# A change to a kernel

A Trainium2 kernel in Tile for eight cores. Each change is traced through the code before it is run; then its result is given, and at the end why.

## The inputs

From the reference program:

~~~python
kernel_name = 'mk_adj_preln_d1_adj_256_38f256'
_drawn_inputs = setup_float32
def setup_float32(seed: int = 0):
    np.random.seed(seed)
    _w = jnp.asarray
    def _rec_inputs():
        import jax
        import jax.numpy as jnp
        _gk = jax.random.key(0)
        x = -0.0005207 + 1.001 * jax.random.normal(jax.random.fold_in(_gk, 1), (8192, 256), jnp.float32)
        _w = (1.0 + jnp.arange(8192, dtype=jnp.float32)) ** -0.5
        _w = _w / _w.mean()
        _pij = jnp.clip(0.000488281 * _w[:, None] * _w[None, :], 0.0, 1.0)
        _a = jax.random.uniform(jax.random.fold_in(_gk, 2), (8192, 8192)) < _pij
        _a = jnp.logical_or(_a, jnp.eye(8192, dtype=bool))
        _af = _a.astype(jnp.float32)
        adj = _af
        return x, adj
    x, adj = _rec_inputs()
    def _L0_gnn_setup():
        import jax, jax.numpy as jnp
        import numpy as np
        N = 8192
        F = 256
        NEG_INF = -9000000000000000.0
        ALPHA = 0.2
        THRESH = 1e-06
        key = jax.random.key(0)
        k1, k2, k3, k4 = jax.random.split(key, 4)
        x = jax.random.normal(k1, (N, F), jnp.float32)
        h0 = jax.random.normal(k2, (N, F), jnp.float32)
        limit = float(np.sqrt(6.0 / (2 * F + 1)) * 1.414)
        a = jax.random.uniform(k3, (2 * F, 1), jnp.float32, -limit, limit)
        temp = jnp.zeros((5,), jnp.float32)
        adj = jax.random.bernoulli(k4, 0.005, (N, N)).astype(jnp.float32)
        adj = jnp.maximum(adj, jnp.eye(N, dtype=jnp.float32))
        return {'x': x, 'h0': h0, 'a': a, 'temp': temp, 'adj': adj, 'l': 1}
    _L0_gnn_all = _L0_gnn_setup()
    _L0_gnn_in = {k: v for k, v in _L0_gnn_all.items() if k in ('h0', 'a', 'temp', )}
    del _L0_gnn_all
    return {
        "x": x,
        "adj": adj,
        "L0_gnn_h0": _L0_gnn_in["h0"],
        "L0_gnn_a": _L0_gnn_in["a"],
        "L0_gnn_temp": _L0_gnn_in["temp"],
    }
def setup_float32(seed=0):
    import zlib
    import numpy as np
    out = dict(_drawn_inputs(seed))
    spreads = {'L0_gnn_temp': (0.0, 0.8)}
    factors = {}
    for name, (base, spread) in spreads.items():
        noise = np.random.default_rng([zlib.crc32(name.encode()), seed]).standard_normal(out[name].shape)
        drawn = base * np.exp(spread * noise) if base else spread * noise
        out[name] = jnp.asarray(drawn.astype(out[name].dtype))
    for name, factor in factors.items():
        out[name] = (out[name] * factor).astype(out[name].dtype)
    return out
def setup_inputs():
    return {k: jnp.asarray(v).astype(jnp.bfloat16) for k, v in setup_float32(0).items()}
~~~

## The kernel

This version passes the check below.

~~~python
from contextlib import ExitStack
import numpy as np
import ml_dtypes
from concourse import mybir
BF = mybir.dt.bfloat16
F32 = mybir.dt.float32
A = mybir.AluOpType
AF = mybir.ActivationFunctionType
NA = 3
THRESH = 1e-6
EPS = 1e-5
PSL = 384
def input_shard_spec():
    c8 = ("core_a", "core_b", "hbm")
    return {"adj": (c8, None), "x": (c8, None), "L0_gnn_h0": (c8, None)}
def kernel(tc, ins, outs):
    nc = tc.nc
    ET = mybir.EngineType
    adj, x, h0 = ins["adj"], ins["x"], ins["L0_gnn_h0"]
    a_in, temp = ins["L0_gnn_a"], ins["L0_gnn_temp"]
    out = outs[0]
    groups = [list(range(8))]
    p = np.arange(128)
    ident_d = nc.inline_tensor(np.eye(128).astype(ml_dtypes.bfloat16), name="c_ident")
    jm = np.zeros((128, 132), np.float32)
    jm[:, :128] = (p[:, None] % 32 == p[None, :] % 32)
    jm[:, 128:] = (p[:, None] // 32 == np.arange(4)[None, :])
    jm_d = nc.inline_tensor(jm, name="c_jm")
    adjv = adj.rearrange("(qi pb ii par) (R q c) -> par pb q ii qi R c", qi=4, pb=4, ii=32, par=2, R=8, q=4)
    def rows(t):
        return t.rearrange("(q pb jj par) f -> q jj pb (par f)", q=4, pb=4, jj=32, par=2)
    xv, h0v = rows(x), rows(h0)
    outv = out.rearrange("(R q pb jj par) f -> par pb q jj R f", R=8, q=4, pb=4, jj=32, par=2)
    xs = ExitStack()
    with tc.sbuf_pool(name="p0", bufs=1) as p0, tc.sbuf_pool(name="pw", bufs=1) as pw, tc.sbuf_pool(name="pm", bufs=1) as pm:
        hm = p0.tile([128, 8, 258], BF, name="hm")
        featA = p0.tile([128, 8, NA, 256], BF, name="featA")
        sm = p0.tile([128, 64], F32, name="sm")
        coe, Ds, invD = sm[:, 0:5], sm[:, 8:16], sm[:, 16:24]
        c2p, hc1, k0, nc3, gam = (sm[:, i:i + 1] for i in range(24, 29))
        c1c = sm[:, 1:2]
        kap, fs = sm[:, 32:40], sm[:, 40:48]
        DT = p0.tile([128, 8, 2], F32, name="DT")
        D2 = p0.tile([128, 8, 8], BF, name="D2")
        ucol = p0.tile([128, 8, 4], F32, name="ucol")
        c32 = p0.tile([128, 4], F32, name="c32")
        ft = p0.tile([128, 256], BF, name="ft")
        zz = p0.tile([128, 8, 5], F32, name="zz")
        Wt = [pw.tile([128, 32, 128, 2], BF, name=f"W{b}", offset=b * 16384) for b in range(8)]
        hoff = 6 * 16384
        O_ST, O_MX, O_H = 0, 12288, 20480 + 2048
        O_R = O_H + 33024
        O_MXD = O_R + 4096
        def ht(shape, dt, name, off):
            return pw.tile(shape, dt, name=name, offset=hoff + off)
        h_all = pm.tile([128, 8, 8, 258], BF, name="h_all", offset=O_H)
        r_row = pm.tile([128, 8, 256], BF, name="r_row", offset=O_R)
        rr = r_row[:].rearrange("p R c -> p (R c)")
        with tc.psum_pool(name="acc", bufs=2) as accp, tc.psum_pool(name="s2p", bufs=2) as s2p:
            with tc.collective(replica_groups=groups, shared_outs=[r_row[:], h_all[:], featA[:]], sems=6) as c1:
                order = tc.manual_schedule(engines={ET.PE, ET.DVE, ET.Activation, ET.Pool, ET.SP})
                order.__enter__()
                xt = ht([128, 4, 2, 256], BF, "xt", 0)
                for q in range(4):
                    eng = nc.sync if q % 2 == 0 else nc.scalar
                    eng.dma_start(out=xt[32 * q:32 * q + 32].rearrange("p pb par f -> p pb (par f)"), in_=xv[q])
                ident = ht([128, 128], BF, "ident", 12288)
                nc.gpsimd.dma_start(ident[:], ident_d[:])
                jt = ht([128, 132], F32, "jt", 12288 + 256)
                nc.gpsimd.dma_start(jt[:], jm_d[:])
                a_sb = ht([128, 4], BF, "a_sb", 13120)
                nc.gpsimd.dma_start(a_sb[:], a_in.rearrange("(w p) o -> p (w o)", w=4, p=128))
                tb = ht([128, 5], BF, "tb", 13152)
                nc.gpsimd.dma_start(tb[:], temp[:].partition_broadcast(128))
                nc.vector.memset(c32[:, 0:1], 1.0 / 32)
                nc.vector.memset(c32[:, 1:2], EPS)
                h = ht([128, 8, 256], BF, "h", 4096)
                stats = ht([128, 8, 6], F32, "stats", 13184)
                mv = ht([128, 8, 2], F32, "mv", 13376)
                rstd = ht([128, 8], F32, "rstd", 13440)
                nmr = ht([128, 8], F32, "nmr", 13472)
                sd = ht([128, 8], F32, "sd", 14336)
                nc.scalar.activation(sd[:, 0:1], c32[:, 1:2], AF.Sqrt)
                hT = ht([128, 2, 8, 128], BF, "hT", 8192)
                with tc.psum_pool(name="hps", bufs=1) as hps:
                    tps = [hps.tile([128, 8, 128], BF, name=f"tp{fc}") for fc in range(2)]
                    def stat(hh):
                        ks = slice(4 * hh, 4 * hh + 4)
                        for k in range(4 * hh, 4 * hh + 4):
                            nc.vector.bn_stats(stats[:, k], xt[:, k % 4, k // 4])
                            if k > 4 * hh:
                                nc.vector.bn_aggr(mv[:, k - 1], stats[:, k - 1])
                        nc.vector.bn_aggr(mv[:, k], stats[:, k])
                        nc.scalar.activation(sd[:, ks], mv[:, ks, 1], AF.Sqrt, bias=c32[:, 1:2])
                    def inv(hh):
                        ks = slice(4 * hh, 4 * hh + 4)
                        nc.vector.reciprocal(rstd[:, ks], sd[:, ks])
                        nc.vector.scalar_tensor_tensor(nmr[:, ks], mv[:, ks, 0], -1.0, rstd[:, ks], A.mult, A.mult)
                    def relu_act(k):
                        nc.scalar.activation(h[:, k], xt[:, k % 4, k // 4], AF.Relu, scale=rstd[:, k:k + 1], bias=nmr[:, k:k + 1])
                    def relu_ts(eng, k):
                        eng.tensor_scalar(h[:, k], xt[:, k % 4, k // 4], mv[:, k, 0:1], rstd[:, k:k + 1], A.subtract, A.mult)
                        eng.tensor_scalar(h[:, k], h[:, k], 0.0, None, A.max)
                    def flip_h(hh, order):
                        for k in order:
                            for fc in range(2):
                                nc.tensor.transpose(tps[hh][:, 4 * fc + k], h[:, 4 * hh + k, fc * 128:(fc + 1) * 128], ident[:])
                    stat(0)
                    nc.vector.bn_stats(stats[:, 4], xt[:, 0, 1])
                    inv(0)
                    for k in range(3):
                        relu_act(k)
                    relu_ts(nc.gpsimd, 3)
                    flip_h(0, range(4))
                    for k in range(5, 8):
                        nc.vector.bn_stats(stats[:, k], xt[:, k % 4, k // 4])
                        nc.vector.bn_aggr(mv[:, k - 1], stats[:, k - 1])
                    nc.vector.bn_aggr(mv[:, 7], stats[:, 7])
                    nc.scalar.activation(sd[:, 4:8], mv[:, 4:8, 1], AF.Sqrt, bias=c32[:, 1:2])
                    nc.scalar.activation(c32[:, 2:3], c32[:, 1:2], AF.Exp)
                    inv(1)
                    for k in range(4, 8):
                        relu_ts(nc.vector, k)
                        if k == 5:
                            nc.vector.tensor_copy(hT[:, 0, 0:4], tps[0][:, 0:4])
                            nc.scalar.copy(hT[:, 1, 0:4], tps[0][:, 4:8])
                    flip_h(1, range(4))
                    nc.vector.tensor_copy(hT[:, 0, 4:8], tps[1][:, 0:4])
                    nc.scalar.copy(hT[:, 1, 4:8], tps[1][:, 4:8])
                    rps = hps.tile([128, 256], F32, name="rps")
                    fu = hps.tile([128, 48], F32, name="fu")
                    hTq = hT[:].rearrange("f c (par pb) (q jj) -> f c q pb jj par", par=2, q=4)
                    for q in range(4):
                        for fc in range(2):
                            nc.tensor.matmul(
                                rps[32 * q:32 * q + 32, :],
                                a_sb[:, 2 + fc:3 + fc].broadcast_to([128, 32]),
                                hTq[:, fc, q],
                                start=(fc == 0), stop=(fc == 1),
                            )
                    rmine = ht([128, 256], BF, "rmine", 13504)
                    nc.scalar.activation(rmine[:], rps[:], AF.Exp, scale=0.8)
                    c1.remote_dma_broadcast_einops(r_row[:], rmine[:], remote_sem=c1.sems[0], repeat="R p c -> S p R c")
                    c1.wait_inc(c1.sems[0], 16, acquire=[r_row[:]])
                    fps = fu[:, 0:16].rearrange("p (k w) -> p k w", w=2)
                    for k in range(8):
                        for fc in range(2):
                            nc.tensor.matmul(fps[:, k], hT[:, fc, k], a_sb[:, fc::2], start=(fc == 0), stop=(fc == 1))
                    fsb = ht([128, 8, 2], F32, "fsb", 14016)
                    nc.vector.tensor_copy(fsb[:], fps)
                    D = Ds
                    nc.scalar.activation(D, fsb[:, :, 1], AF.Exp, scale=0.2)
                    f2q = ht([128, 8, 2], F32, "f2q", 14272)
                    nc.vector.tensor_tensor(f2q[:], fsb[:], fsb[:], A.mult)
                    mk = ht([128, 8, 4], F32, "mk", 14080)
                    nc.vector.tensor_tensor(
                        mk[:], fsb[:, :, 0:1].broadcast_to([128, 8, 4]),
                        jt[:, 128:132].unsqueeze(1).broadcast_to([128, 8, 4]), A.mult,
                    )
                    nc.vector.tensor_tensor(hm[:, :, 257], f2q[:, :, 0], f2q[:, :, 1], A.max)
                    nc.vector.tensor_copy(hm[:, :, 256], D)
                    ups = fu[:, 16:48]
                    nc.tensor.matmul(ups, jt[:, 0:128], mk[:].rearrange("p a b -> p (a b)"), start=True, stop=True)
                    for k in range(8):
                        if k % 3 == 1:
                            nc.scalar.activation(hm[:, k, 0:256], h[:, k], AF.Copy, scale=D[:, k:k + 1])
                            if k == 4:
                                nc.scalar.activation(ucol[:].rearrange("p a b -> p (a b)"), ups, AF.Exp, scale=-0.8)
                        else:
                            nc.vector.tensor_scalar(hm[:, k, 0:256], h[:, k], D[:, k:k + 1], None, A.mult)
                    for hh in range(4):
                        c1.remote_dma_broadcast_einops(
                            h_all[:, :, 2 * hh:2 * hh + 2], hm[:, 2 * hh:2 * hh + 2],
                            remote_sem=c1.sems[1 + hh], repeat="R p k f -> S p R k f",
                        )
                        c1.wait_inc(c1.sems[1 + hh], 16, acquire=[h_all[:, :, 2 * hh:2 * hh + 2]])
                    nc.scalar.activation(invD, fsb[:, :, 1], AF.Exp, scale=-0.2)
                    nc.scalar.activation(coe, tb[:], AF.Exp, scale=-1.0)
                    nc.vector.tensor_scalar(coe, coe, 1.0, None, A.add)
                    nc.vector.reciprocal(coe, coe)
                    c0c, c2c, c3c = sm[:, 0:1], sm[:, 2:3], sm[:, 3:4]
                    nc.vector.tensor_scalar(c2p, c2c, -1.0, 1.0, A.mult, A.add)
                    nc.vector.tensor_scalar(hc1, c1c, 0.5, None, A.mult)
                    nc.vector.tensor_scalar(nc3, c3c, -1.0, None, A.mult)
                    omc1 = sm[:, 29:30]
                    nc.vector.tensor_scalar(omc1, c1c, -1.0, 1.0, A.mult, A.add)
                    nc.vector.tensor_tensor(k0, omc1, c0c, A.mult)
                    nc.vector.tensor_tensor(gam, omc1, k0, A.subtract)
                    nc.vector.tensor_scalar(DT[:, :, 0], D, THRESH, None, A.mult)
                    nc.vector.tensor_scalar(DT[:, :, 1], D, -THRESH, None, A.mult)
                nc.scalar.activation(D2[:], h_all[:, :, :, 256], AF.Square)
                ph2p = xs.enter_context(tc.psum_pool(name="ph2", bufs=1))
                accs, s2s, cnt, sqq = {}, {}, {}, {}
                Wf = [W[:].rearrange("p k i t -> p k (i t)").bitcast(F32) for W in Wt]
                def load(b, g):
                    n = 4 * b + g
                    if b < 6:
                        k = n % 7
                    elif b == 6:
                        k = (3, 0, 1, 2)[g]
                    else:
                        k = (4, 5, 6, 4)[g]
                    if k < 4:
                        st = pw.tile([128, 2048], BF, name=f"sw{k}", offset=7 * 16384 + 4096 * k)
                    else:
                        st = pm.tile([128, 2048], BF, name=f"st{k - 4}", offset=O_ST + 4096 * (k - 4))
                    for q in range(4):
                        nc.sync.dma_start(out=st[32 * q:32 * q + 32].rearrange("p (R c) -> p R c", R=8), in_=adjv[b // 4, b % 4, q][:, g])
                    return st
                def make_mx(b, g, name, off, lo=0, hi=2048):
                    mx = pm.tile([128, hi - lo], BF, name=name, offset=off)
                    nc.vector.tensor_scalar(mx[:], rr[:, lo:hi], ucol[:, b, g:g + 1], None, A.max)
                    return mx
                def flip(b, g, st, lo=0, hi=2048):
                    nc.vector.transpose(
                        Wf[b][:, lo // 64:hi // 64, 32 * g:32 * g + 32],
                        st[:, lo:hi].bitcast(F32).rearrange("p (k j) -> p k j", j=32),
                    )
                pend, early = [], []
                def begin(b, half):
                    gd, gp = (0, 1) if half == 0 else (2, 3)
                    st_d, st_p = load(b, gd), load(b, gp)
                    i = half if b < 5 else 0
                    mxp = make_mx(b, gp, f"mxp{i}", O_MX + 4096 * i)
                    nc.gpsimd.tensor_tensor(st_p[:], st_p[:], mxp[:], A.mult)
                    return [(b, gd, st_d), (b, gp, st_p)]
                def produce(b, half, mid=None):
                    cur = early.pop() if early else begin(b, half)
                    _, gd, st_d = cur[0]
                    cut = 2048 - PSL
                    old = list(pend)
                    pend.clear()
                    if mid:
                        mid()
                    if old:
                        flip(*old[0])
                    mxd = make_mx(b, gd, "mxd", O_MXD)
                    if old:
                        flip(*old[1])
                    nc.gpsimd.tensor_tensor(st_d[:, cut:], st_d[:, cut:], mxd[:, cut:], A.mult)
                    nc.vector.tensor_tensor(st_d[:, 0:cut], st_d[:, 0:cut], mxd[:, 0:cut], A.mult)
                    pend.extend(cur)
                def produce0():
                    H = 1024
                    sts = {g: load(0, g) for g in (1, 0, 3, 2)}
                    mx = {g: pm.tile([128, 2048], BF, name=n, offset=o) for g, n, o in ((1, "mxp0", O_MX), (3, "mxp1", O_MX + 4096))}
                    mxd = pm.tile([128, 2048], BF, name="mxd", offset=O_MXD)
                    def ts(dst, g, lo):
                        nc.vector.tensor_scalar(dst, rr[:, lo:lo + H], ucol[:, 0, g:g + 1], None, A.max)
                    def tt(eng, m, g, lo):
                        eng.tensor_tensor(sts[g][:, lo:lo + H], sts[g][:, lo:lo + H], m, A.mult)
                    for g in (1, 3):
                        ts(mx[g][:, 0:H], g, 0)
                        tt(nc.gpsimd, mx[g][:, 0:H], g, 0)
                    for lo in (0, H):
                        for n, g in enumerate((0, 2)):
                            ts(mxd[:, n * H:n * H + H], g, lo)
                        for n, g in enumerate((0, 2)):
                            tt(nc.vector, mxd[:, n * H:n * H + H], g, lo)
                        if lo == 0:
                            for g in (1, 3):
                                ts(mx[g][:, H:], g, H)
                                tt(nc.gpsimd, mx[g][:, H:], g, H)
                        for g in (0, 2):
                            flip(0, g, sts[g], lo, lo + H)
                        if lo:
                            early.append(begin(1, 0))
                        for g in (1, 3):
                            flip(0, g, sts[g], lo, lo + H)
                def acc_todo(b, c):
                    if b == 0:
                        pairs = [(R, par) for hh in range(2) for par in range(2) for R in range(4 * hh, 4 * hh + 4)][2 * c:2 * c + 2]
                    else:
                        pairs = [(c, 0), (c, 1)]
                    return [(R, par, pb) for R, par in pairs for pb in range(4)]
                def acc_mm(b, R, par, pb):
                    n = cnt[b] = cnt.get(b, -1) + 1
                    nc.tensor.matmul(
                        accs[b][:], Wt[b][:, 4 * R + pb, :, par], h_all[:, R, 4 * par + pb, 0:257],
                        start=(n == 0), stop=(n == 63),
                    )
                def square(b, r0, nr, i):
                    if b in (5, 6):
                        sq = pm.tile([128, 4 * nr, 128, 2], BF, name=f"sqs{i}", offset=O_MX + 4096 + 2048 * i)
                    elif b == 7:
                        sq = pm.tile([128, 4 * nr, 128, 2], BF, name=f"sqe{i}", offset=8192 * i)
                    else:
                        sq = ht([128, 4 * nr, 128, 2], BF, f"sq{i}", 8192 * i)
                    nc.scalar.activation(sq[:], Wt[b][:, 4 * r0:4 * r0 + 4 * nr], AF.Square)
                    return sq
                def s2_mm(b, R, par, pb):
                    nr = 1 if b in (5, 6) else 4
                    r0 = R // nr * nr
                    nc.tensor.matmul(
                        s2s[b][:, 0:1], sqq[b, r0][:, 4 * (R - r0) + pb, :, par], D2[:, R, 4 * par + pb:4 * par + pb + 1],
                        start=(R + par + pb == 0), stop=(R == 7 and par == 1 and pb == 3),
                    )
                todo = {}
                def at(c, fn, *args):
                    todo.setdefault(c, []).append((fn, args))
                def do_square(b, r0, nr, i):
                    sqq[b, r0] = square(b, r0, nr, i)
                def start_block(b):
                    accs[b] = accp.tile([128, 257], F32, name="acc")
                    s2s[b] = s2p.tile([128, 4], F32, name="s2")
                LAG = 4
                for b in range(8):
                    at(8 * b, start_block, b)
                    if b in (5, 6):
                        for r in range(8):
                            at(8 * b + max(r - 3 + LAG + 1, 0), do_square, b, r, 1, r % 3)
                    else:
                        at(8 * b, do_square, b, 0, 4, 0)
                        at(8 * b + 5, do_square, b, 4, 4, 1)
                def stream(lo, hi, fill=None):
                    for c in range(lo, hi):
                        for fn, args in todo.pop(c, []):
                            fn(*args)
                        main = [(acc_mm, (c // 8,) + t) for t in acc_todo(c // 8, c % 8)] if c < 64 else [next(fill) for _ in range(8)]
                        e = c - LAG
                        side = [(s2_mm, (e // 8, e % 8, par, pb)) for par in range(2) for pb in range(4)] if 0 <= e < 64 else []
                        for k, (fn, args) in enumerate(main):
                            fn(*args)
                            if side:
                                side[k][0](*side[k][1])
                def epi_a(b):
                    acc = accs[b]
                    zr, S2n, cD, tm, zD = (zz[:, b, i:i + 1] for i in range(5))
                    nc.vector.reciprocal(zr, acc[:, 256:257])
                    nc.vector.tensor_tensor(zD, zr, Ds[:, b:b + 1], A.mult)
                    nc.scalar.activation(ft[:], acc[:, 0:256], AF.Copy, scale=zD)
                def epi_b(b):
                    zr, S2n, cD, tm, zD = (zz[:, b, i:i + 1] for i in range(5))
                    hb = hm[:, b, 0:256]
                    nc.vector.tensor_scalar(S2n, s2s[b][:, 0:1], zr, zr, A.mult, A.mult)
                    nc.vector.tensor_scalar(cD, S2n, -0.5, c2p, A.mult, A.add)
                    if b == 7:
                        nc.vector.tensor_scalar(hb, hb, cD, None, A.mult)
                    else:
                        nc.scalar.activation(hb, hb, AF.Copy, scale=cD)
                def epilogue2(b):
                    zr, S2n, cD, tm, zD = (zz[:, b, i:i + 1] for i in range(5))
                    hb = hm[:, b, 0:256]
                    nc.vector.tensor_tensor(ft[:], ft[:], hb, A.add)
                    nc.vector.tensor_scalar(hb, ft[:], DT[:, b, 0:1], DT[:, b, 1:2], A.min, A.max)
                    nc.vector.tensor_tensor(hb, ft[:], hb, A.subtract)
                    nc.scalar.activation(tm, S2n, AF.Identity, scale=hc1, bias=k0)
                    nc.scalar.activation(kap[:, b:b + 1], tm, AF.Copy, scale=invD[:, b:b + 1])
                    nc.scalar.activation(tm, tm, AF.Identity, scale=nc3, bias=c1c)
                    nc.scalar.activation(fs[:, b:b + 1], tm, AF.Copy, scale=zr)
                for b in range(9):
                    if b == 0:
                        produce0()
                        continue
                    if b < 8:
                        produce(b, 0)
                    else:
                        for it in pend:
                            flip(*it)
                    if b >= 1:
                        stream(8 * b - 8, 8 * b - 4)
                    if b >= 3:
                        epilogue2(b - 3)
                        if b - 3 == NA - 1:
                            c1.remote_dma_broadcast_einops(featA[:], hm[:, 0:NA, 0:256], remote_sem=c1.sems[5], repeat="R p k f -> S p R k f")
                            c1.wait_inc(c1.sems[5], 16, acquire=[featA[:]])
                    if b < 8:
                        produce(b, 1, (lambda: epi_a(b - 2)) if b >= 2 else None)
                    else:
                        epi_a(6)
                    if b >= 1:
                        stream(8 * b - 4, 8 * b)
                    if b >= 2:
                        epi_b(b - 2)
                ph2 = [ph2p.tile([128, 2, 256], F32, name=f"ph{i}") for i in range(4)]
                def a_mm(b, R, k):
                    nc.tensor.matmul(
                        ph2[b % 4][:, b // 4], Wt[b][:, 4 * R + k % 4, :, k // 4], featA[:, R, k],
                        start=(R == 0 and k == 0 and b < 4), stop=False, skip_group_check=True,
                    )
                fill = iter([(a_mm, (b, R, k)) for b in range(8) for R in range(8) for k in range(NA)])
                stream(64, 64 + LAG, fill)
                for fn, args in fill:
                    fn(*args)
                epilogue2(6)
                epi_a(7)
                epi_b(7)
                epilogue2(7)
                order.__exit__(None, None, None)
            NB = 8 - NA
            featB = pm.tile([128, 8, NB, 256], BF, name="featB", offset=0)
            with tc.collective(replica_groups=groups, shared_outs=[featB[:]], sems=1) as c2:
                c2.remote_dma_broadcast_einops(featB[:], hm[:, NA:8, 0:256], remote_sem=c2.sems[0], repeat="R p k f -> S p R k f")
                c2.wait_inc(c2.sems[0], 16, acquire=[featB[:]])
            og = [pm.tile([128, 8, 256], BF, name=f"og{b}", offset=O_H + 4096 * b) for b in range(7)]
            og7 = [pm.tile([128, 8, 128], BF, name=f"og7{n}", offset=O_H + 7 * 4096 + 2048 * n) for n in range(2)]
            base = pm.tile([128, 4, 2, 256], BF, name="base", offset=O_R)
            h0t = pm.tile([128, 4, 2, 256], BF, name="h0t", offset=O_MXD)
            for q in range(4):
                nc.sync.dma_start(out=base[32 * q:32 * q + 32].rearrange("p pb par f -> p pb (par f)"), in_=xv[q])
                nc.sync.dma_start(out=h0t[32 * q:32 * q + 32].rearrange("p pb par f -> p pb (par f)"), in_=h0v[q])
            for b in range(8):
                tmp = accp.tile([128, 257], F32, name="acc")
                nc.vector.scalar_tensor_tensor(tmp[:, 0:256], hm[:, b, 0:256], kap[:, b:b + 1], base[:, b % 4, b // 4], A.mult, A.add)
                nc.vector.scalar_tensor_tensor(base[:, b % 4, b // 4], h0t[:, b % 4, b // 4], gam, tmp[:, 0:256], A.mult, A.add)
            with tc.collective(replica_groups=groups, shared_outs=[o[:] for o in og + og7], sems=9) as c3:
                for b in range(8):
                    bs = base[:, b % 4, b // 4]
                    pieces = [(0, 256)] if b < 7 else [(0, 128), (128, 256)]
                    for n, (lo, hi) in enumerate(pieces):
                        for R in range(8):
                            for k in range(NB):
                                kk = NA + k
                                nc.tensor.matmul(
                                    ph2[b % 4][:, b // 4, lo:hi], Wt[b][:, 4 * R + kk % 4, :, kk // 4], featB[:, R, k, lo:hi],
                                    start=False, stop=(R == 7 and k == NB - 1), skip_group_check=True,
                                )
                        nc.vector.scalar_tensor_tensor(bs[:, lo:hi], ph2[b % 4][:, b // 4, lo:hi], fs[:, b:b + 1], bs[:, lo:hi], A.mult, A.add)
                        g = og[b][:, :, lo:hi] if b < 7 else og7[n][:]
                        c3.remote_dma_broadcast_einops(g, bs[:, lo:hi], remote_sem=c3.sems[b + n], repeat="R p f -> S p R f")
                        c3.wait_inc(c3.sems[b + n], 16, acquire=[g])
                        for q in range(4):
                            eng = (nc.sync, nc.scalar)[q % 2]
                            eng.dma_start(out=outv[b // 4, b % 4, q][:, :, lo:hi], in_=g[32 * q:32 * q + 32])
            xs.close()
~~~

## The check

Each version is built for the chip and then run in the instruction-level simulator with its race detector on. The run must end, and the outputs must be finite and agree with the reference within bounds. A version can fail by a data race, a semaphore race, a deadlock, NaN or inf, wrong values, a read of memory that it has not written, or a refusal by the build. The simulator fills memory that was never written with NaN and refuses most reads of bytes that still belong to an earlier tile. Tile gives a tile its slot at its first write; tiles of one tag take their slots in the order in which the code first writes them, while other ready work may be reordered; a deadlock over slots is found when the kernel is built.

## Change 1, to the kernel above

~~~diff
--- before.py
+++ after.py
@@ -216,18 +216,21 @@
                         Wf[b][:, lo // 64:hi // 64, 32 * g:32 * g + 32],
                         st[:, lo:hi].bitcast(F32).rearrange("p (k j) -> p k j", j=32),
                     )
-                pend, early = [], []
+                pend, early, last = [], [], []
                 def begin(b, half):
                     gd, gp = (0, 1) if half == 0 else (2, 3)
                     st_d, st_p = load(b, gd), load(b, gp)
-                    i = half if b < 5 else 0
+                    i = half if b < 6 else 0
                     mxp = make_mx(b, gp, f"mxp{i}", O_MX + 4096 * i)
-                    nc.gpsimd.tensor_tensor(st_p[:], st_p[:], mxp[:], A.mult)
+                    if (b, half) == (7, 1):
+                        last.append((st_p, mxp))
+                    else:
+                        nc.gpsimd.tensor_tensor(st_p[:], st_p[:], mxp[:], A.mult)
                     return [(b, gd, st_d), (b, gp, st_p)]
                 def produce(b, half, mid=None):
                     cur = early.pop() if early else begin(b, half)
                     _, gd, st_d = cur[0]
-                    cut = 2048 - PSL
+                    cut = 2048 - (PSL if 1 < b < 6 else 0)
                     old = list(pend)
                     pend.clear()
                     if mid:
@@ -237,8 +240,11 @@
                     mxd = make_mx(b, gd, "mxd", O_MXD)
                     if old:
                         flip(*old[1])
-                    nc.gpsimd.tensor_tensor(st_d[:, cut:], st_d[:, cut:], mxd[:, cut:], A.mult)
+                    if cut < 2048:
+                        nc.gpsimd.tensor_tensor(st_d[:, cut:], st_d[:, cut:], mxd[:, cut:], A.mult)
                     nc.vector.tensor_tensor(st_d[:, 0:cut], st_d[:, 0:cut], mxd[:, 0:cut], A.mult)
+                    if last:
+                        nc.vector.tensor_tensor(last[0][0][:], last[0][0][:], last[0][1][:], A.mult)
                     pend.extend(cur)
                 def produce0():
                     H = 1024
@@ -260,7 +266,7 @@
                         if lo == 0:
                             for g in (1, 3):
                                 ts(mx[g][:, H:], g, H)
-                                tt(nc.gpsimd, mx[g][:, H:], g, H)
+                                tt(nc.gpsimd if g == 1 else nc.vector, mx[g][:, H:], g, H)
                         for g in (0, 2):
                             flip(0, g, sts[g], lo, lo + H)
                         if lo:
~~~

### Trace

1. The hunks in order.
 - `pend, early, last = [], [], []`: a new Python list.
 - `i = half if b < 6 else 0`: (b=5, half=1) moves from `mxp0` to `mxp1`, at pm offset O_MX+4096.
 - `begin(7, 1)` no longer issues the Pool product on `st_p`; it stores `(st_p, mxp)`.
 - `cut` is 2048 for b = 1, 6, 7 and stays 1664 for b = 2..5. The Pool slice is skipped when `cut` is 2048.
 - `produce` issues a DVE product from `last[0]` after the `st_d` product.
 - `produce0`: the upper-half product for g=3 moves from Pool to DVE.
 No PSUM bank, semaphore or shape changes.

2. Addresses of the moved buffer. O_MX = 12288, so `mxp0` is bytes 12288..16384 and `mxp1` is 16384..20480. `sqs{i}` is at `O_MX + 4096 + 2048 * i`, each 4·128·2·2 = 2048 bytes, so `sqs0..2` cover 16384..22528. O_H is 22528, so nothing reaches `h_all`. `mxp1` of block 5 shares bytes with `sqs0` and `sqs1`.

3. Can block 5's `mxp1` be alive when `sqs0` is first written? `begin(5,1)` runs at loop b=5, inside `produce(5, 1, ...)`. Squares for block 5 are at `8 * b + max(r - 3 + LAG + 1, 0)`: r=0 gives 40+2 = 42, r=7 gives 49. Chunk 42 is emitted by `stream(40, 44)`, at loop b=6. The order is therefore: DVE writes `mxp1`, Pool reads it, and a loop later ACT writes `sqs0`. The tile's release depends on all its accessors, so ACT's first write waits for Pool's read. The earlier user of `mxp1` is (4,1), whose Pool product precedes in code. After block 5 no `mxp1` is made, since b=6 and 7 take i=0, so none appears while block 6's `sqs` tiles (chunks 50..57) are alive. An off-by-one to b < 7 would have interleaved (6,1)'s `mxp1` with block 5's `sqs` tiles (chunks 42..49); b < 6 does not.

4. Can ACT's wait on that Pool read close a cycle? The Pool product of (5,1) needs `load(5,3)` and the DVE `make_mx`. The load has n=23, k=2, `sw2`; the preceding user is n=16, (4,0), flipped in `produce(4,1)`. `make_mx` waits only for (4,1)'s Pool read. Neither depends on chunk 42. No cycle.

5. `mxp0` for the remaining calls: (5,0), (6,0), (6,1), (7,0), (7,1). Each write comes on DVE after the previous user's Pool product in code, and Tile supplies that wait. For (7,1) the preceding Pool read is (7,0)'s, which needs `load(7,1)` into k=5, `st1`; its previous user is n=19, (4,3), flipped in `produce(5,0)`. That closes.

6. The deferred product. In `produce(7,1)`, `early` is empty (only `begin(1, 0)` was put there), so `begin(7,1)` runs and appends once. Loads: g=2 takes k=6 (`st2`, last used by n=20, (5,0)); g=3 takes k=4, the same `st0` that (7,0) still holds. The DMA for (7,3) is coded before `flip(*old[0])`, which reads the old `st0`.
 DVE order now: `make_mx` for `mxp0`; `epi_a(5)`; flip of (7,0); `make_mx` for `mxd`; flip of (7,1); full product on `st2`; product on the new `st0`; and at b=8 the flips of (7,2), (7,3).

7. Does DVE block on `st0` before freeing it? The new product needs the DMA, and the DMA needs the old tile's release, which depends on the flip of (7,0). That flip is earlier on DVE. Had the product been placed in `begin`, DVE would have waited for its own later instruction; at its actual place the dependency points backwards. The DMA on SP is the last load, so no other load queues behind it that the flip could need. The flip of (7,0) itself writes `W7`, over the `sw0..3` bytes at 7·16384; the last holders (6,2), (6,3) are flipped in `produce(7,0)`. No cycle.

8. Does anything overwrite `mxp0` of (7,1) before its now later read? `mxd` is at O_MXD, beyond `r_row`. Block 6's `sqs` start at 16384. `sqe1` covers 8192..16384 and does overlap, but it is emitted at chunk 61, in b=8's second stream. `sqe0` covers 0..8192 (`st0`, `st1`) and comes at chunk 56, after the `for it in pend` flips. Its ACT square also reads `W7`, which those flips write. Both are ordered by tile release.

9. Is the (7,3) product done once, and before its flip? `if last:` is tested in each `produce`, but `last` fills only in the final call. `pend.extend(cur)` follows it, and the flip at b=8 reads the product on the same engine. The Trainium skill warns that DVE's DRAIN does not make a same-engine read-after-write safe; a semaphore is needed. Tile's RAW tracking emits it, and no critical section suppresses it here. Operands are bf16 SBUF tiles starting at partition 0, so the quadrant hazard does not arise. Legal.

10. `cut` = 2048. For b = 1, 6, 7 the DVE slice is `0:2048` of both `st_d` and `mxd`, each [128, 2048], so every column is multiplied exactly once. For b = 2..5 Pool still takes 1664..2048. The guard avoids an empty slice. (1,0) comes through `early`, where only the `st_p` product was already issued; its `st_d` is untouched until here. Values are complete.

11. `produce0`. At lo=0, the loop over (1, 3) issues `ts(mx[3][:, H:], 3, H)` on DVE and then the product on DVE over `sts[3][:, 1024:2048]`. Pool meanwhile may still work on `sts[3][:, 0:1024]` with `mx[3][:, 0:H]`: disjoint columns. The flip of g=3 at lo=0 reads columns 0..1024 and waits for Pool; the one at lo=H reads columns multiplied on DVE earlier. Pool's product for (1, H:) remains. Four upper-half products, g = 0, 1, 2, 3, are each issued once. `begin(1,0)` then takes `mxp0`, after Pool's two reads of g=1's `mx`. No missing product.

12. Later collectives. `featB` spans 8·5·256·2 = 20480 bytes at offset 0, over `st`, `mxp0` and `mxp1`. The deferred DVE read of `mxp0` precedes the flips of b=8, hence the squares of block 7 and the end of the ordered region. The moved `mxp1` bytes are rewritten by `sqs0`/`sqs1` long before. The local ordering ahead of `c2` is no weaker. PSUM use is untouched: `epi_a(5)` still precedes chunk 56, where `acc` for block 7 takes its slot.

13. Weighing. The riskiest new access is the DVE product on the reused `st0` of (7,3): a cycle would arise if it preceded `flip(*old[0])`, but it is emitted after that flip and before the b=8 flips. The second risk, `mxp1` against `sqs0`, closes through the chunk number 42 at loop b=6. Arithmetic stays the same products at bf16. No fault was found; the forecast is a pass.

Verdict before the run: it passes the check (chance of passing: 93 in 100).

### Result

The version passed the check.

## Why change 1 passed

A near version deadlocked:

~~~text
concourse.bass_interp.DeadlockException: Deadlock detected!
Tile base_2011 (needed by I-2013, InstDMACopy from kernel.py::402) is waiting for a slot of tag 'offset=55552 bytes=4096 bufs=1 align_bytes=32' of pool 'pm' (bufs=1); all of that tag's slots are held by r_row_121.
Tile st0_1504 (needed by I-1505, InstDMACopy from kernel.py::208) is waiting for a slot of tag 'offset=0 bytes=4096 bufs=1 align_bytes=32' of pool 'pm' (bufs=1); all of that tag's slots are held by st0_1400.
If the tiles on a line above must be live at the same time, raise bufs= for their tag or give some of them another tag.
[cut]
~~~

From that version to this one:

~~~diff
--- before.py
+++ after.py
@@ -217,5 +217,5 @@
                         st[:, lo:hi].bitcast(F32).rearrange("p (k j) -> p k j", j=32),
                     )
-                pend, early = [], []
+                pend, early, last = [], [], []
                 def begin(b, half):
                     gd, gp = (0, 1) if half == 0 else (2, 3)
@@ -223,6 +223,8 @@
                     i = half if b < 6 else 0
                     mxp = make_mx(b, gp, f"mxp{i}", O_MX + 4096 * i)
-                    eng = nc.vector if (b, half) == (7, 1) else nc.gpsimd
-                    eng.tensor_tensor(st_p[:], st_p[:], mxp[:], A.mult)
+                    if (b, half) == (7, 1):
+                        last.append((st_p, mxp))
+                    else:
+                        nc.gpsimd.tensor_tensor(st_p[:], st_p[:], mxp[:], A.mult)
                     return [(b, gd, st_d), (b, gp, st_p)]
                 def produce(b, half, mid=None):
@@ -242,4 +244,6 @@
                         nc.gpsimd.tensor_tensor(st_d[:, cut:], st_d[:, cut:], mxd[:, cut:], A.mult)
                     nc.vector.tensor_tensor(st_d[:, 0:cut], st_d[:, 0:cut], mxd[:, 0:cut], A.mult)
+                    if last:
+                        nc.vector.tensor_tensor(last[0][0][:], last[0][0][:], last[0][1][:], A.mult)
                     pend.extend(cur)
                 def produce0():
~~~

The place most likely to break is the last input tile. `load(7, 3)` takes k = 4, so it reuses `st0`, which `load(7, 0)` filled and which is freed only by `flip(*old[0])` in `produce(7, 1)`. Between `order.__enter__()` and `order.__exit__(None, None, None)`, where `order` is `tc.manual_schedule(...)`, DVE is among the engines listed, and its work appears to keep the written order.

The near version issued the (7, 1) product in `begin` through `eng = nc.vector`. That stood on DVE ahead of `flip(*old[0])`: the product needs the DMA into the new `st0`, the DMA needs the old tile released, and the release needs a flip queued behind the product. Its message shows the slot wait in this: `st0_1504`, needed by a DMA, waits for the slot held by `st0_1400`. The line on `base_2011` and `r_row_121` is likely only a consequence, since `r_row` is still read by a `make_mx` stuck behind the product.

Here `last.append((st_p, mxp))` defers the product, and `if last:` issues it after both flips, so on DVE the product's dependency points backwards. Pool held the product in the original kernel, so DVE could still reach the flip. The rule, that a tile waits for its slot until the earlier holder is released, comes from the message; the order comes from the code.

On a chip. No chip run of this version is shown, and a pass in the simulator leaves that open.

The trace in hindsight. The forecast was right. Step 7 decided it, and named the very placement in `begin` that deadlocked. Step 6 gives the slots and the DVE order correctly.

Step 8 holds on recount: `sqe0` has 16·128·2·2 = 8192 bytes, lies over `st0` and `st1` and comes after the flips, and `sqe1` comes at chunk 61.

The result settles steps 3 and 11: `mxp1` under `sqs0`, and the moved g = 3 product.

To carry over. When a product moves from Pool to DVE under a manual schedule, check that its input DMA does not reuse a slot whose releasing flip stands later on DVE.
